# A change to a kernel

A Trainium2 kernel in raw Bass. Each change is traced through the code before it is run; then its result is given, and at the end why.

## The inputs

The reference program's inputs, by name, type and shape:

~~~text
x: float32 [6250, 256]
src: int32 [100000]
dst: int32 [100000]
edge_type_8: int32 [100000]
L0_gnn_W1: float32 [256, 128]
L0_gnn_b1: float32 [128]
L0_gnn_W2: float32 [128, 256]
L0_gnn_b2: float32 [256]
L0_ffn_router_w: float32 [8, 256]
L0_ffn_w1: float32 [8, 256, 256]
L0_ffn_b1: float32 [8, 256]
L0_ffn_w2: float32 [8, 256, 256]
L0_ffn_b2: float32 [8, 256]
L1_gnn_W: float32 [8, 256, 256]
L1_gnn_attn_src: float32 [8, 32]
L1_gnn_attn_dst: float32 [8, 32]
L1_ffn_Wr: float32 [256, 8]
L1_ffn_br: float32 [8]
L1_ffn_W1: float32 [8, 256, 512]
L1_ffn_b1: float32 [8, 512]
L1_ffn_W2: float32 [8, 512, 256]
L1_ffn_b2: float32 [8, 256]
L1_ffn_gamma: float32 [256]
L1_ffn_beta: float32 [256]
~~~

## The kernel

This version passes the check below. Parts that the changes do not touch are left out, as marked.

~~~python
from contextlib import ExitStack
import concourse.bass as bass
from concourse import mybir
ALU = mybir.AluOpType
ACT = mybir.ActivationFunctionType
F32 = mybir.dt.float32
BF16 = mybir.dt.bfloat16
I32 = mybir.dt.int32
AX = mybir.AxisListType.X
P = 128
NODES = 6250
D = 256
KD = D // P
HID = 128
EDGES = 100000
TYPES = 8
HEADS = 8
HD = D // HEADS
EXPERTS = 8
FF = 512
NT = -(-NODES // P)
NPAD = NT * P
ET = -(-EDGES // P)
STEPS = -(-(ET + NT - 1) // 16) * 16
ETP = ET + 2
SCH = -(-(STEPS + 8) // P)
PSTEPS = SCH * P
# ... lines 28 to 33 left out
ROW = D + HEADS
GT = 7
NG = NT // GT
GH = GT * P // 2
HW = HD + 1
SBS = 16
NSB = STEPS // SBS
RB = 3
LINK = P + 1
# ... lines 43 to 49 left out
        self.sem = ctx.enter_context(nc.semaphore(name))
        self.base = 0
    def lift(self, engine):
        engine.sem_inc(self.sem, 1)
        self.base = 1
    def after(self, n):
        self.base += n
class Tally:
    def __init__(self, engine, counts, start=0):
        self.engine, self.sem, self.start, self.base, self.n = engine, counts.sem, start, counts.base, 0
    def up(self):
        self.n += 1
        return 1
    def value(self):
        return self.base + self.start + self.n
def load_registers(engine, name, row, start, count, top=None):
    regs = [engine.alloc_register(f"{name}_{engine.engine.name}_{q}") for q in range(count)]
    engine.load(regs, row[0:1, bass.ds(start, count)])
    return regs if top is None else [engine.snap(r, min_val=0, max_val=top) for r in regs]
# ... lines 69 to 88 left out
def gnn_ffn_kernel(nc, x, src, dst, typ, src_e, dst_first, dst_firsts, g_w1, g_b1, g_w2, g_b2, m_rw, m_w1, m_b1,
# ... lines 90 to 92 left out
    def sb(name, shape, dt=F32, where=ctx):
        return where.enter_context(nc.sbuf_tensor(name, shape, dt))
    def sig(name):
        return Count(ctx, nc, name)
    with ctx:
        t_gcn = [nc.dram_tensor(f"t_gcn{k}", (NPAD, HID), F32, kind="Internal").ap() for k in range(2)]
        t_msg = nc.dram_tensor("t_msg", (NPAD * TYPES, ROW), F32, kind="Internal").ap()
        t_same = nc.dram_tensor("t_same", (PSTEPS, LINK), F32, kind="Internal").ap()
        t_same8 = nc.dram_tensor("t_same8", (PSTEPS // SBS, SBS, HEADS, LINK), F32, kind="Internal").ap()
        t_near = nc.dram_tensor("t_near", (PSTEPS // SBS, SBS * P), BF16, kind="Internal").ap()
# ... lines 103 to 109 left out
        big = sb("big", [P, NT * ROW])
# ... lines 111 to 115 left out
        through = sb("through", [1, PSTEPS])
# ... lines 117 to 119 left out
        iota = sb("iota", [P, P])
        ident = sb("ident", [P, P])
        iota8m = sb("iota8m", [P, 8])
        ones = sb("ones", [1, P])
        minus_p = sb("minus_p", [P, 1])
        dinv = sb("dinv", [P, NT])
# ... lines 126 to 131 left out
        ps = [psum[:, b, :] for b in range(8)]
        s_in = sig("s_in")
        s_out = sig("s_out")
        s_pool = sig("s_pool")
        s_dve = sig("s_dve")
        s_act = sig("s_act")
        s_pe = sig("s_pe")
        s_row = [sig(f"s_row{j}") for j in range(RB * SBS)]
        s_stage = sig("s_stage")
        s_used = sig("s_used")
        s_clear = sig("s_clear")
        s_hot = sig("s_hot")
        s_added = sig("s_added")
        s_ld = [sig(f"s_ld{j}") for j in range(4)]
        s_same = sig("s_same")
        s_a, s_b, s_c, s_d, s_e, s_f = (sig(f"s_{k}") for k in "abcdef")
        with nc.Block() as b:
            @b.vector
            def _(v):
                for s in (s_pool, s_dve, s_act, s_pe, s_stage, s_used, s_clear, s_hot, s_added, s_a, s_b, s_c, s_d, s_e, s_f):
                    s.lift(v)
        gcn_rows = ctx.enter_context(ExitStack())
        idx1 = sb("idx1", [P, ETP], I32, gcn_rows)
# ... lines 155 to 158 left out
        w1 = sb("w1", [P, KD, HID], F32, gcn_rows)
        b1 = sb("b1", [P, HID], F32, gcn_rows)
        b2 = sb("b2", [P, D], F32, gcn_rows)
        firsts_i = sb("firsts_i", [P, -(-ETP // P)], I32, gcn_rows)
        def build_hot(v, buf, start, ramp, n=8):
            return v.tensor_tensor(buf, dloc[:, bass.ds(start, n)].unsqueeze(2).to_broadcast([P, n, P]),
                                   ramp.unsqueeze(1).to_broadcast([P, n, P]), ALU.is_equal)
        with ExitStack() as ph:
            acc = big[:, 0:NT * HID].rearrange("p (n f) -> p n f", f=HID)
            wide_acc = big[:, 0:(NT + GROUP - 1) * HID].rearrange("p (n f) -> p n f", f=HID)
# ... lines 169 to 177 stand in the diff
            s_rows = s_row[SCH:SCH + NG]
# ... lines 179 to 186 stand in the diff
                step_i = sb("step_i", [P, SCH], I32, dg)
                nid_i = sb("nid_i", [P, NT], I32, dg)
                pcol = sb("pcol", [P, 1], F32, dg)
                stepf = sb("stepf", [P, SCH], F32, dg)
                krow = sb("krow", [1, ETP], F32, dg)
                kall = dloc[:, 0:ETP]
                tf = sb("tf", [P, SCH], F32, dg)
                ti = sb("ti", [P, SCH], I32, dg)
                nf = sb("nf", [P, SCH], F32, dg)
                n128 = sb("n128", [P, SCH], F32, dg)
                raw = [[sb(f"raw{k}_{c}", [P, P], I32, dg) for c in range(SCH)] for k in range(3)]
                rowf = [[sb(f"rowf{k}_{c}", [P, P], F32, dg) for c in range(2)] for k in range(6)]
# ... lines 199 to 234 stand in the diff
                    sp.wait_ge(s_same.sem, s_same.base + 32)
# ... lines 236 to 245 stand in the diff
                        g.wait_ge(s_tile.sem, s_tile.base + 2 * p + 2)
                        for n in range(p * GT, (p + 1) * GT):
# ... lines 248 to 278 stand in the diff
                        v.wait_ge(s_row[k].sem, s_row[k].base + 48)
                        if k >= 2:
                            v.wait_ge(s_act.sem, s_act.base + k - 1)
                        r, q = [raw[m][k][:] for m in range(3)], [rowf[m][k % 2][:] for m in range(6)]
                        v.tensor_scalar(q[0], r[0], n128[:, k:k + 1], None, ALU.add).then_inc(c.sem, c.up())
                        v.tensor_copy(q[1], r[0]).then_inc(c.sem, c.up())
                        v.tensor_copy(q[2], r[2]).then_inc(c.sem, c.up())
                        v.wait_ge(c.sem, c.value())
                        v.tensor_scalar(q[4], q[0], 0.0, None, ALU.is_ge).then_inc(c.sem, c.up())
                        v.wait_ge(c.sem, c.value())
                        v.scalar_tensor_tensor(q[4], q[0], float(P - 1), q[4], ALU.is_le, ALU.mult).then_inc(c.sem, c.up())
                        v.wait_ge(c.sem, c.value())
                        v.scalar_tensor_tensor(q[5], q[1], 1.0, q[4], ALU.add, ALU.mult).then_inc(c.sem, c.up())
                        v.wait_ge(c.sem, c.value())
                        v.scalar_tensor_tensor(near[:, k, :], q[0], 1.0, q[4], ALU.add, ALU.mult).then_inc(c.sem, c.up())
                        v.tensor_tensor(same[:, k, 1:P], q[5][:, 1:P], q[5][:, 0:P - 1], ALU.is_equal).then_inc(c.sem, c.up())
                        v.scalar_tensor_tensor(q[3], r[1], float(TYPES), r[2], ALU.mult, ALU.add).then_inc(c.sem, c.up())
                        v.wait_ge(c.sem, c.value())
# ... lines 297 to 360 stand in the diff
                    v.tensor_tensor(lntmp[:], me, mo, ALU.subtract).then_inc(c.sem, c.up())
                    v.tensor_tensor(rstd[:], ve, vo, ALU.add).then_inc(c.sem, c.up())
                    v.wait_ge(c.sem, c.value())
                    v.tensor_scalar(mean[:], mean[:], 0.5, None, ALU.mult).then_inc(c.sem, c.up())
# ... lines 365 to 367 left out
                    v.wait_ge(c.sem, c.value())
                    v.tensor_scalar(rstd[:], rstd[:], 1.0 / D, EPS, ALU.mult, ALU.add).then_inc(s_norm.sem, 1)
                    v.wait_ge(s_norm.sem, s_norm.base + 2)
# ... lines 371 to 405 stand in the diff
                        "p (h s) -> p h s", s=8)[:, :, 0]).then_inc(c.sem, c.up())
                    v.memset(big[:, NT * HID:(NT + GROUP - 1) * HID], 0.0).then_inc(c.sem, c.up())
                    v.wait_ge(s_act.sem, s_act.base + SCH)
                    v.tensor_scalar(past[:], slot[:], 911.0, None, ALU.mult).then_inc(c.sem, c.up())
                    v.tensor_scalar(fetch[:], slot[:].rearrange("p (q s) -> p q s", s=GROUP)[:, :, GROUP - 1], 3, None,
                                    ALU.arith_shift_right).then_inc(c.sem, c.up())
                    by_group = nrow[:].rearrange("p (q s) -> p q s", s=GROUP)
                    v.wait_ge(c.sem, c.value())
                    v.tensor_scalar(past[:], past[:], 16, None, ALU.arith_shift_right).then_inc(c.sem, c.up())
                    v.wait_ge(c.sem, c.value())
                    v.scalar_tensor_tensor(slot[:], past[:], -float(RING), slot[:], ALU.mult, ALU.add).then_inc(c.sem, c.up())
                    v.wait_ge(c.sem, c.value())
                    v.tensor_tensor(past[:].rearrange("p (q s) -> p q s", s=GROUP), by_group,
                                    by_group[:, :, 0:1].to_broadcast([1, PSTEPS // GROUP, GROUP]), ALU.subtract).then_inc(c.sem, c.up())
                    v.wait_ge(c.sem, c.value())
# ... lines 421 to 437 stand in the diff
                            t.wait_ge(s_act.sem, s_act.base + k)
                        for m in range(2):
                            t.transpose(ps[2][:, m * P:(m + 1) * P], rowf[2 * m][k % 2][:], ident[:])
                            t.transpose(ps[2][0:1, (m + 2) * P:(m + 3) * P], rowf[5][k % 2][:, m * (P - 1):m * (P - 1) + 1], ident[:])
                        t.transpose(ps[3][:, 0:P], rowf[3][k % 2][:], ident[:])
                        t.transpose(ps[3][0:1, 2 * P:3 * P], tf[:, k:k + 1], ident[:])
                        t.transpose(ps[3][0:1, P:2 * P], nf[:, k:k + 1], ident[:]).then_inc(s_pe.sem, 1)
# ... lines 445 to 451 left out
                    def project(n):
                        t.wait_ge(s_added.sem, s_added.base + n + 1)
                        if n >= 3:
                            t.wait_ge(s_e.sem, s_e.base + n - 2)
                        for k in range(KD):
                            m = t.matmul(ps[4 + n % 3][:, 0:HID], xnt[n % 4][:, k * P:(k + 1) * P], w1[:, k, :],
# ... lines 458 to 481 stand in the diff
                        a.wait_ge(s_pe.sem, s_pe.base + k + 2)
                        w = slice(k * P, (k + 1) * P)
                        for m, o in enumerate((dloc, typf)):
                            a.copy(o[:, w], ps[2][:, m * P:(m + 1) * P]).then_inc(s_b.sem, 1)
                        for m, o in enumerate((onward, through)):
                            a.copy(o[:, w], ps[2][0:1, (m + 2) * P:(m + 3) * P]).then_inc(s_b.sem, 1)
                        a.copy(slot[:, w], ps[3][0:1, 2 * P:3 * P]).then_inc(s_b.sem, 1)
                        a.copy(idx3[:, w], ps[3][:, 0:P]).then_inc(s_b.sem, 1)
# ... lines 490 to 495 stand in the diff
                        if n < NT:
                            a.wait_ge(s_hot.sem, s_hot.base + n + 1)
                            if n >= 4:
                                a.wait_ge(s_f.sem, s_f.base + n - 3)
# ... lines 500 to 519 stand in the diff
            s_act.after(SCH)
            s_b.after(7 * SCH)
# ... lines 522 to 535 stand in the diff
                with nc.Block() as b, ExitStack() as cv:
                    ring = sb(f"ring{conv}", [P, RING, HID], F32, cv)
                    def sums(q):
                        bank = 2 * (q % 2)
                        return psum[:, bank:bank + 2, :].rearrange("p b (r f) -> p (b r) f", f=HID)
                    @b.gpsimd
                    def _(g):
                        freed_to = g.alloc_register(f"freed{conv}")
                        freed_at = g.alloc_register(f"freed_at{conv}")
                        for p in range(HALVES):
# ... lines 546 to 550 left out
                            for j in range(min(8, ET - 8 * p)):
                                g.indirect_dma_start(out=ring[:, p % HALF_RING * 8 + j, :], out_offset=None, in_=t_gcn[conv],
                                                     in_offset=bass.IndirectOffsetOnAxis(ap=idx1[:, p * 8 + j:p * 8 + j + 1], axis=0)
                                                     ).then_inc(s_row[p % HALF_RING].sem, 16)
                    @b.sync
                    def _(sp):
                        for p in range(HALVES):
                            sp.wait_ge(s_row[p % HALF_RING].sem, s_row[p % HALF_RING].base + 128 * (p // HALF_RING) + 16 * min(8, ET - 8 * p))
                            sp.sem_inc(s_c.sem, 1)
                    def ended_by(q):
                        return 0 if q < HALVES else min(GROUP * q + GROUP - ETP + 1, NT)
                    @b.scalar
                    def _(a):
                        rows_of = t_gcn[1].rearrange("(n p) f -> p n f", p=P)
                        def store(q):
                            n = slice(ended_by(q - 1), ended_by(q))
# ... lines 567 to 650 left out
        with ExitStack() as mo:
# ... lines 652 to 657 left out
            with ExitStack() as ex:
# ... lines 659 to 664 left out
                with ExitStack() as ph:
# ... lines 666 to 698 left out
                    vector_steps = []
# ... lines 700 to 974 left out
                with ExitStack() as ph:
# ... lines 976 to 991 left out
                    vector_steps = []
# ... lines 993 to 995 left out
                    with nc.Block() as b:
# ... lines 997 to 1029 left out
                            def up(i):
                                batch(t, up_of, 1, i)
                                t.wait_ge(s_flat.sem, s_flat.base + i + 1)
                                if i >= 2:
                                    t.wait_ge(s_biased.sem, s_biased.base + i - 1)
                                e = t.snap(up_of[i % 8], min_val=0, max_val=EXPERTS - 1)
                                for k in range(KD):
                                    m = t.matmul(ps[2 + i % 2][:, 0:D], xt[i % 3][:, k * P:(k + 1) * P], w1[:, e, k, :],
                                                 start=(k == 0), stop=(k == KD - 1))
                                m.then_inc(s_up.sem, 1)
# ... lines 1040 to 1082 left out
                        def _(v):
# ... lines 1084 to 1086 left out
                            def bias(i):
# ... lines 1088 to 1155 left out
            with ExitStack() as ph:
# ... lines 1157 to 1162 left out
                rows = [sb(f"a_rows{k}", [P, TYPES, HEADS, HW], F32, ph) for k in range(2)]
                s_comb, s_eps, s_seen, s_spread, s_inv, s_norm = (sig(f"s_p_{k}") for k in ("comb", "eps", "seen", "spread", "inv", "norm"))
                s_turned, s_flat, s_wide, s_left, s_right, s_attn = (
# ... lines 1166 to 1290 left out
            acc = big[:].rearrange("p (n w) -> p n w", w=ROW)
            with ExitStack() as ph:
                ring = xs_ring[:].rearrange("p (s h c) -> p s h c", h=HEADS, c=HW)
                hot = [sb(f"a_hot{k}", [P, SBS, P], F32, ph) for k in range(2)]
                near = [sb(f"a_near{k}", [P, SBS * P], BF16, ph) for k in range(2)]
# ... lines 1296 to 1351 left out
                with nc.Block() as b:
# ... lines 1353 to 1363 left out
                    def _(sp):
# ... lines 1365 to 1368 left out
                        def nodes(n):
# ... lines 1370 to 1384 left out
                    def _(a):
# ... lines 1386 to 1403 left out
                        def tables(n):
                            if n >= 2:
                                a.wait_ge(s_chain.sem, chain(n - 2, "behind"))
                            at = slice(n * SBS, (n + 1) * SBS)
                            a.copy(thru[n % 2][:, :, 1:SBS + 1],
                                   through[:, at].unsqueeze(1).to_broadcast([1, HEADS, SBS])).then_inc(s_linked.sem, 1)
                            a.copy(onw[n % 2][:, :, 1:SBS + 1], onward[:, at].unsqueeze(1).to_broadcast([1, HEADS, SBS])).then_inc(s_linked.sem, 1)
                        for k in range(-1, NSB + 1):
# ... lines 1412 to 1415 left out
                                a.wait_ge(s_cross.sem, cross(k, "sum"))
# ... lines 1417 to 1423 left out
                                a.wait_ge(s_cross.sem, cross(k, "rows"))
# ... lines 1425 to 1430 left out
                            if 0 <= k < NSB:
                                a.wait_ge(s_chain.sem, chain(k, "fall"))
                                a.activation(fade[:], fade[:], ACT.Exp,
                                             scale=joined[0:1, k * SBS:k * SBS + 1]).then_inc(s_fade.sem, 1)
# ... lines 1435 to 1516 left out
                    def _(v):
# ... lines 1518 to 1543 left out
                                v.wait_ge(s_cross.sem, cross(n - 2, "sum"))
# ... lines 1545 to 1584 left out
                        def weigh(q):
                            n, h = divmod(q, 2)
                            v.wait_ge(s_soft.sem, s_soft.base + 2 * n + 1)
                            rows = ring[:, slots(n, h), :, 0:HD]
# ... lines 1589 to 1651 left out
        with ExitStack() as ph:
# ... lines 1653 to 1672 left out
            LAST = NODES - (NT - 1) * P
            s_div, s_res, s_var, s_root, s_ready, s_xn, s_turn, s_flat = (
                sig(f"s_t_{k}") for k in ("div", "res", "var", "root", "ready", "xn", "turn", "flat"))
            vector_steps = []
            with ExitStack() as nz, nc.Block() as b:
# ... lines 1678 to 1743 left out
                def _(a):
# ... lines 1745 to 1747 left out
                    def normalise(n):
# ... lines 1749 to 1751 left out
                        a.activation(xn[n % 4][:], xs[:, n, :], ACT.Identity, bias=shift[:, n:n + 1],
                                     scale=rstd[:, n:n + 1]).then_inc(s_xn.sem, 1)
# ... lines 1754 to 1766 left out
                def _(t):
# ... lines 1768 to 1774 left out
                    def feature_sums(n):
                        rows = P if n < NT - 1 else LAST
# ... lines 1777 to 1787 left out
            vector_steps = []
# ... lines 1789 to 1877 left out
            with nc.Block() as b:
# ... lines 1879 to 1898 left out
                def _(a):
                    with a.Fori(0, NG) as i:
                        for e in range(2):
                            for u in range(UE):
# ... lines 1903 to 1906 left out
                                a.activation(hid[0][:, f, q * GH:(q + 1) * GH], ps[u % 4][:, 0:GH], ACT.Gelu,
                                             bias=b1[e][:, f:f + 1]).then_inc(s_act.sem, 1)
# ... lines 1909 to 1971 left out
def kernel(x, src, dst, edge_type_8, L0_gnn_W1, L0_gnn_b1, L0_gnn_W2, L0_gnn_b2, L0_ffn_router_w,
# ... lines 1973 to 1991 left out
        "src_e": tiles(src, 0).T,
# ... lines 1993 to 2010 left out
    for name, a in arrays.items():
        a = np.ascontiguousarray(a)
        feeds[f"in_{name}"] = a
        args.append(nc.dram_tensor(f"in_{name}", a.shape, mybir.dt.from_np(a.dtype), kind="ExternalInput").ap())
# ... lines 2015 to 2018 left out
~~~

## The check

Each version is built for the chip and then run in the instruction-level simulator with its race detector on. The run must end, and the outputs must be finite and agree with the reference within bounds. A version can fail by a data race, a semaphore race, a deadlock, NaN or inf, wrong values, a read of memory that it has not written, or a refusal by the build. The simulator fills memory that was never written with NaN and refuses most reads of bytes that still belong to an earlier tile.

## Change 1, to the kernel above

~~~diff
--- before.py
+++ after.py
@@ -169,9 +169,10 @@
             hot_at = (NT + GROUP - 1) * HID
             hot = [big[:, hot_at + k * 8 * P:hot_at + (k + 1) * 8 * P].rearrange("p (s e) -> p s e", e=P) for k in range(2)]
             xn, xnt = ([big[:, hot_at + k * D:hot_at + (k + 1) * D] for k in range(m, m + 4)] for m in (0, 4))
-            kcmp = big[:, hot_at:hot_at + SCH * ETP].rearrange("p (c e) -> p c e", e=ETP)
+            kcmp = big[:, hot_at + 8 * D:hot_at + 8 * D + 4 * ETP].rearrange("p (c e) -> p c e", e=ETP)
             GW = GT * P
             FT = -(-ETP // P)
+            prev = big[:, hot_at + 8 * D + 4 * ETP:hot_at + 8 * D + 4 * ETP + 2 * P].rearrange("p (k e) -> p k e", e=P)
             tile_i = past[:, 0:ETP]
             first_i = nrow[:, 0:ETP]
             nodes_i = idx3[:, 0:GW]
@@ -179,8 +180,18 @@
             s_counted, s_tile, s_norm, s_deg, s_wide = s_row[37:42]
             s_got = [s_ld[1]] + s_row[42:48]
             vector_steps = []
-            EARLY = 3
-            late = {3 + GT * (p - EARLY): p for p in range(EARLY, NG)}
+            s_begun = s_clear
+            EARLY = 5
+            EARLY_COUNTS = {0: 1, 2: 2, 5: 3}
+            LATE_AT = EARLY * FT - 1
+            SCALED = 5
+            TABLES = {30 + 3 * k: k for k in range(SCH)}
+            LASTS = {max(0, 6 * p - 5): p for p in range(NG)}
+            SCALES = {36 + 2 * g: g for g in range(SCALED)}
+            def on_vector(p, f):
+                return p == 0 and f % 2 == 0
+            def begun_by(i, vector):
+                return sum(on_vector(k // FT, k % FT) == vector for k in range(i + 1))
             with ExitStack() as dg, nc.Block() as b:
                 iota_i = sb("iota_i", [P, P], I32, dg)
                 pcol_i = sb("pcol_i", [P, 1], I32, dg)
@@ -199,36 +210,41 @@
                 same = sb("same", [P, SCH, LINK], F32, dg)
                 near = sb("near", [P, SCH, P], BF16, dg)
                 deg = sb("deg", [P, NT], F32, dg)
-                first = sb("first", [P, FT], F32, dg)
+                first = sb("first", [P, NG, FT], F32, dg)
                 nodes_f = sb("nodes", [P, GW], F32, dg)
                 nodes = nodes_f[:]
                 nid = sb("nid", [P, NT], F32, dg)
                 began = [sb(f"began{k}", [P, GW], BF16, dg) for k in range(4)]
+                found = sb("found", [P, GT, P], BF16, dg)
                 ones_b = sb("ones_b", [P, 1], BF16, dg)
+                halves_b = sb("halves_b", [P, 1], BF16, dg)
                 zeros_b = sb("zeros_b", [1, P], BF16, dg)
                 tile_of = sb("tile_of", [P, NT], I32, dg)
                 rows = sb("rows", [P, NT, P], I32, dg)
                 below = sb("below", [P, 2, NT + 1], F32, dg)
-                prev = sb("prev", [P, 2, P], F32, dg)
                 @b.sync
                 def _(sp):
+                    sp.dma_start(firsts_i[:], dst_firsts).then_inc(s_ld[3].sem, 16)
                     sp.dma_start(first_i, dst_first).then_inc(s_ld[2].sem, 16)
-                    sp.dma_start(firsts_i[:], dst_firsts).then_inc(s_ld[3].sem, 16)
                     xr = x.rearrange("(n p) f -> p n f", p=P)
                     for g in range(NG):
                         sp.dma_start(xs[:, g * GT:(g + 1) * GT, :], xr[:, g * GT:(g + 1) * GT, :]).then_inc(s_got[g].sem, 16)
-                    sp.dma_start(idx1[:], src_e).then_inc(s_ld[0].sem, 16)
                     sp.dma_start(w1[:], g_w1.rearrange("(k p) f -> p k f", p=P)).then_inc(s_in.sem, 16)
                     sp.dma_start(gw2[:], g_w2).then_inc(s_in.sem, 16)
                     sp.dma_start(b1[:], g_b1.to_broadcast([P, HID])).then_inc(s_in.sem, 16)
                     sp.dma_start(b2[:], g_b2.to_broadcast([P, D])).then_inc(s_in.sem, 16)
-                    sp.wait_ge(s_d.sem, s_d.base + SCH)
-                    sp.dma_start(t_same.rearrange("(c p) e -> p c e", p=P), same[:]).then_inc(s_same.sem, 16)
-                    sp.dma_start(t_near.rearrange("b (j e) -> (b j) e", e=P).rearrange("(c p) e -> p c e", p=P), near[:]).then_inc(s_same.sem, 16)
+                    sp.dma_start(idx1[:], src_e).then_inc(s_ld[0].sem, 16)
                     rows_of = t_gcn[0].rearrange("(n p) f -> p n f", p=P)
                     for g in range(NG):
                         n = slice(g * GT, (g + 1) * GT)
-                        sp.wait_ge(s_wide.sem, s_wide.base + g + 1)
+                        if g == NG - 1:
+                            sp.wait_ge(s_d.sem, s_d.base + SCH)
+                            sp.dma_start(t_same.rearrange("(c p) e -> p c e", p=P), same[:]).then_inc(s_same.sem, 16)
+                            sp.dma_start(t_near.rearrange("b (j e) -> (b j) e", e=P).rearrange("(c p) e -> p c e", p=P), near[:]).then_inc(s_same.sem, 16)
+                        if g < SCALED:
+                            sp.wait_ge(s_wide.sem, s_wide.base + g + 1)
+                        else:
+                            sp.wait_ge(s_e.sem, s_e.base + (g + 1) * GT)
                         sp.dma_start(rows_of[:, n, :], acc[:, n, :]).then_inc(s_out.sem, 16)
                     sp.wait_ge(s_ld[0].sem, s_ld[0].base + 16)
                     sp.wait_ge(s_in.sem, s_in.base + 64)
@@ -236,10 +252,10 @@
                     sp.wait_ge(s_out.sem, s_out.base + 16 * NG)
                 @b.gpsimd
                 def _(g):
+                    g.iota(nodes_i, [[1, GW]], base=0, channel_multiplier=0).then_inc(s_pool.sem, 1)
+                    g.iota(tile_i, [[1, ETP]], base=0, channel_multiplier=0).then_inc(s_pool.sem, 1)
                     g.iota(iota_i[:], [[1, P]], base=0, channel_multiplier=0).then_inc(s_pool.sem, 1)
                     g.iota(pcol_i[:], [[0, 1]], base=0, channel_multiplier=1).then_inc(s_pool.sem, 1)
-                    g.iota(nodes_i, [[1, GW]], base=0, channel_multiplier=0).then_inc(s_pool.sem, 1)
-                    g.iota(tile_i, [[1, ETP]], base=0, channel_multiplier=0).then_inc(s_pool.sem, 1)
                     g.iota(step_i[:], [[P, SCH]], base=0, channel_multiplier=1).then_inc(s_pool.sem, 1)
                     g.iota(nid_i[:], [[P, NT]], base=0, channel_multiplier=1).then_inc(s_pool.sem, 1)
                     def last_rows(p):
@@ -248,31 +264,30 @@
                             g.indirect_dma_start(out=rows[:, n, :], out_offset=None, in_=dst,
                                                  in_offset=bass.IndirectOffsetOnAxis(ap=tile_of[:, n:n + 1], axis=0)
                                                  ).then_inc(s_rows[p].sem, 16)
-                    last_rows(0)
+                    for p in range(NG):
+                        last_rows(p)
                     g.wait_ge(s_c.sem, s_c.base + 4)
                     for c in range(SCH):
                         for k, a in enumerate((dst, src, typ)):
                             g.indirect_dma_start(out=raw[k][c][:], out_offset=None, in_=a,
                                                  in_offset=bass.IndirectOffsetOnAxis(ap=ti[:, c:c + 1], axis=0)
                                                  ).then_inc(s_row[c].sem, 16)
-                    for p in range(1, NG):
-                        last_rows(p)
                 @b.vector
                 def _(v):
                     c = Tally(v, s_dve)
                     def begin(p):
+                        v.wait_ge(s_stage.sem, s_stage.base + p + 1)
                         for f in range(FT):
                             i = p * FT + f
-                            if i >= 4:
-                                v.wait_ge(s_counted.sem, s_counted.base + i - 3)
-                            v.tensor_scalar(began[i % 4][:], nodes, first[:, f:f + 1], None, ALU.is_ge).then_inc(s_a.sem, 1)
-                        v.wait_ge(s_a.sem, s_a.base + p * FT + FT)
-                        v.tensor_scalar(first[:], first[:], -float(GW), None, ALU.add).then_inc(s_stage.sem, 1)
-                        v.wait_ge(s_stage.sem, s_stage.base + p + 2)
+                            if on_vector(p, f):
+                                if i >= 4:
+                                    v.wait_ge(s_counted.sem, s_counted.base + i - 3)
+                                v.tensor_scalar(began[i % 4][:], nodes, first[:, p, f:f + 1], None, ALU.is_ge).then_inc(s_a.sem, 1)
                     def count(p):
                         w = slice(p * GT + 1, p * GT + 1 + GT)
                         v.wait_ge(s_counted.sem, s_counted.base + p * FT + FT)
-                        v.tensor_scalar(below[:, 0, w], ps[7][:, 0:GT], -1.0, 0.0, ALU.add, ALU.max).then_inc(s_tile.sem, 1)
+                        by_act = sum(not on_vector(p, f) for f in range(FT))
+                        v.tensor_scalar(below[:, 0, w], ps[7][:, 0:GT], by_act * P / 2 - 1.0, 0.0, ALU.add, ALU.max).then_inc(s_tile.sem, 1)
                         v.wait_ge(s_tile.sem, s_tile.base + 2 * p + 1)
                         v.tensor_copy(tile_of[:, p * GT:(p + 1) * GT], below[:, 0, w]).then_inc(s_tile.sem, 1)
                     def tables(k):
@@ -297,64 +312,74 @@
                         v.sem_inc(s_d.sem, 1)
                     def last_ones(p):
                         w = slice(p * GT, (p + 1) * GT)
-                        found = began[p % 4][:].rearrange("p (n e) -> p n e", e=P)
+                        hit = found[:]
+                        v.wait_ge(c.sem, c.value())
                         v.wait_ge(s_rows[p].sem, s_rows[p].base + 16 * GT)
-                        v.tensor_tensor(found, rows[:, w, :], nid[:, w].unsqueeze(2).to_broadcast([P, GT, P]), ALU.is_le).then_inc(c.sem, c.up())
-                        v.wait_ge(c.sem, c.value())
-                        v.tensor_reduce(below[:, 1, p * GT + 1:p * GT + 1 + GT], found, AX, ALU.add).then_inc(c.sem, c.up())
+                        v.tensor_tensor(hit, rows[:, w, :], nid[:, w].unsqueeze(2).to_broadcast([P, GT, P]), ALU.is_le).then_inc(c.sem, c.up())
+                        v.wait_ge(c.sem, c.value())
+                        v.tensor_reduce(below[:, 1, p * GT + 1:p * GT + 1 + GT], hit, AX, ALU.add).then_inc(c.sem, c.up())
+                    v.memset(ones_b[:], 1.0).then_inc(c.sem, c.up())
+                    v.memset(halves_b[:], -0.5).then_inc(c.sem, c.up())
+                    v.memset(zeros_b[:], 0.0).then_inc(c.sem, c.up())
+                    v.wait_ge(s_pool.sem, s_pool.base + 1)
+                    v.tensor_copy(nodes, nodes_i).then_inc(c.sem, c.up())
+                    v.wait_ge(s_ld[3].sem, s_ld[3].base + 16)
+                    v.tensor_scalar(first[:, 0, :], firsts_i[:], -0.5, None, ALU.add).then_inc(s_stage.sem, 1)
+                    v.wait_ge(c.sem, c.value())
+                    vector_steps.append(c.n)
+                    begin(0)
+                    for p in range(1, NG):
+                        v.tensor_scalar(first[:, p, :], firsts_i[:], -0.5 - p * GW, None, ALU.add).then_inc(s_stage.sem, 1)
+                    v.wait_ge(s_ld[2].sem, s_ld[2].base + 16)
+                    v.tensor_scalar(first_i, first_i, 7, None, ALU.arith_shift_right).then_inc(c.sem, c.up())
                     v.wait_ge(s_pool.sem, s_pool.base + 6)
-                    v.tensor_copy(nodes, nodes_i).then_inc(c.sem, c.up())
                     v.tensor_copy(krow[:], tile_i).then_inc(c.sem, c.up())
+                    v.wait_ge(c.sem, c.value())
+                    v.tensor_scalar(first_i, first_i, float(NT - 1), None, ALU.min).then_inc(c.sem, c.up())
+                    v.memset(below[:, :, 0:1], 0.0).then_inc(c.sem, c.up())
+                    v.wait_ge(c.sem, c.value())
+                    count(0)
+                    v.tensor_tensor(krow[:], krow[:], first_i, ALU.add).then_inc(c.sem, c.up())
+                    v.memset(ones[:], 1.0).then_inc(c.sem, c.up())
+                    v.wait_ge(c.sem, c.value())
+                    vector_steps.append(c.n)
                     v.tensor_copy(iota[:], iota_i[:]).then_inc(c.sem, c.up())
                     v.tensor_copy(pcol[:], pcol_i[:]).then_inc(c.sem, c.up())
                     v.tensor_copy(stepf[:], step_i[:]).then_inc(c.sem, c.up())
                     v.tensor_copy(nid[:], nid_i[:]).then_inc(c.sem, c.up())
-                    v.memset(ones[:], 1.0).then_inc(c.sem, c.up())
-                    v.memset(ones_b[:], 1.0).then_inc(c.sem, c.up())
-                    v.memset(zeros_b[:], 0.0).then_inc(c.sem, c.up())
                     v.memset(same[:, :, 0:1], 1.0).then_inc(s_c.sem, 1)
                     v.memset(same[:, :, P:LINK], 1.0).then_inc(s_c.sem, 1)
-                    v.memset(below[:, :, 0:1], 0.0).then_inc(c.sem, c.up())
-                    v.memset(prev[:], 0.0).then_inc(c.sem, c.up())
-                    v.wait_ge(s_ld[2].sem, s_ld[2].base + 16)
-                    v.tensor_scalar(first_i, first_i, 7, None, ALU.arith_shift_right).then_inc(c.sem, c.up())
+                    v.memset(prev, 0.0).then_inc(c.sem, c.up())
                     v.wait_ge(c.sem, c.value())
                     v.tensor_scalar(ident[:], iota[:], pcol[:, 0:1], None, ALU.is_equal).then_inc(c.sem, c.up())
                     v.tensor_scalar(iota8m[:], iota[:, 0:8], -8.0, None, ALU.add).then_inc(c.sem, c.up())
                     v.tensor_scalar(minus_p[:], pcol[:], -1.0, -1.0, ALU.mult, ALU.add).then_inc(s_c.sem, 1)
-                    v.tensor_scalar(first_i, first_i, float(NT - 1), None, ALU.min).then_inc(c.sem, c.up())
-                    v.wait_ge(c.sem, c.value())
-                    v.tensor_tensor(krow[:], krow[:], first_i, ALU.add).then_inc(c.sem, c.up())
+                    v.wait_ge(c.sem, c.value())
                     v.tensor_copy(prev[:, 0, 1:P], ident[:, 0:P - 1]).then_inc(c.sem, c.up())
                     v.tensor_copy(prev[:, 1, 0:1], ident[:, P - 1:P]).then_inc(c.sem, c.up())
-                    v.wait_ge(s_ld[3].sem, s_ld[3].base + 16)
-                    v.tensor_copy(first[:], firsts_i[:]).then_inc(s_stage.sem, 1)
-                    v.wait_ge(c.sem, c.value())
-                    v.wait_ge(s_stage.sem, s_stage.base + 1)
-                    vector_steps.append(c.n)
-                    begin(0)
                     v.wait_ge(s_pe.sem, s_pe.base + 1)
                     v.tensor_copy(kall[:, 0:392], ps[0][:, 0:392]).then_inc(c.sem, c.up())
                     v.tensor_copy(kall[:, 392:ETP], ps[1][:, 0:ETP - 392]).then_inc(c.sem, c.up())
                     v.wait_ge(c.sem, c.value())
-                    count(0)
-                    for k in range(SCH):
-                        v.tensor_scalar(kcmp[:, k, :], kall, stepf[:, k:k + 1], None, ALU.is_le).then_inc(c.sem, c.up())
-                    v.wait_ge(c.sem, c.value())
-                    v.tensor_reduce(tf[:], kcmp[:, :, 1:ETP], AX, ALU.add).then_inc(c.sem, c.up())
-                    v.wait_ge(c.sem, c.value())
-                    v.tensor_tensor(nf[:], stepf[:], tf[:], ALU.subtract).then_inc(c.sem, c.up())
-                    v.tensor_copy(ti[:], tf[:]).then_inc(c.sem, c.up())
-                    v.wait_ge(c.sem, c.value())
-                    v.tensor_scalar(n128[:], nf[:], -float(P), None, ALU.mult).then_inc(s_c.sem, 1)
-                    v.wait_ge(s_c.sem, s_c.base + 4)
-                    for p in range(1, EARLY):
-                        begin(p)
-                        count(p)
+                    vector_steps.append(c.n)
+                    def steps_past(k):
+                        if k >= 4:
+                            v.wait_ge(c.sem, c.value())
+                        v.tensor_scalar(kcmp[:, k % 4, 1:ETP], kall[:, 1:ETP], stepf[:, k:k + 1], 0.0, ALU.is_le, ALU.add,
+                                        accum_out=tf[:, k:k + 1]).then_inc(c.sem, c.up())
+                    def step_rows():
+                        v.wait_ge(c.sem, c.value())
+                        v.tensor_tensor(nf[:], stepf[:], tf[:], ALU.subtract).then_inc(c.sem, c.up())
+                        v.tensor_copy(ti[:], tf[:]).then_inc(c.sem, c.up())
+                        v.wait_ge(c.sem, c.value())
+                        v.tensor_scalar(n128[:], nf[:], -float(P), None, ALU.mult).then_inc(s_c.sem, 1)
+                        v.wait_ge(s_c.sem, s_c.base + 4)
                     for g in range(NG):
                         v.wait_ge(s_got[g].sem, s_got[g].base + 16)
                         for n in range(g * GT, (g + 1) * GT):
                             v.bn_stats(bn6[:, n, :], xs[:, n, :]).then_inc(c.sem, c.up())
+                        if g in EARLY_COUNTS:
+                            count(EARLY_COUNTS[g])
                     v.wait_ge(c.sem, c.value())
                     me, mo, ve, vo = (bn6[:, :, k] for k in (1, 4, 2, 5))
                     v.tensor_tensor(mean[:], me, mo, ALU.add).then_inc(c.sem, c.up())
@@ -371,35 +396,44 @@
                     v.reciprocal(rstd[:], rstd[:]).then_inc(c.sem, c.up())
                     v.wait_ge(c.sem, c.value())
                     for n in range(NT):
-                        if n % GT == 0:
-                            tables(n // GT)
+                        if n in TABLES:
+                            tables(TABLES[n])
                         if n >= 4:
                             v.wait_ge(s_hot.sem, s_hot.base + n - 3)
                         v.tensor_scalar(xn[n % 4], xs[:, n, :], mean[:, n:n + 1], rstd[:, n:n + 1],
                                         ALU.subtract, ALU.mult).then_inc(s_used.sem, 1)
-                        if n in late:
-                            begin(late[n])
-                        if n - 2 in late:
-                            count(late[n - 2])
-                        if n >= NT - 3 * NG + 1 and (NT - 1 - n) % 3 == 0:
-                            last_ones((n - NT + 3 * NG - 1) // 3)
-                    v.wait_ge(c.sem, c.value())
-                    v.sem_inc(s_deg.sem, 1)
-                    v.wait_ge(s_deg.sem, s_deg.base + 2)
-                    v.tensor_tensor(below[:, :, 1:NT + 1], below[:, :, 1:NT + 1],
-                                    ps[2][:, 0:2 * NT].rearrange("p (k n) -> p k n", k=2), ALU.subtract).then_inc(c.sem, c.up())
-                    v.wait_ge(c.sem, c.value())
-                    v.scalar_tensor_tensor(deg[:], below[:, 0, 1:NT + 1], float(P), below[:, 1, 1:NT + 1], ALU.mult, ALU.add).then_inc(c.sem, c.up())
-                    v.wait_ge(c.sem, c.value())
-                    v.tensor_scalar(deg[:], deg[:], 1.0, None, ALU.add).then_inc(s_deg.sem, 1)
-                    v.wait_ge(s_deg.sem, s_deg.base + 4)
-                    v.reciprocal(dinv[:], deg[:]).then_inc(c.sem, c.up())
+                        if n == 1:
+                            count(EARLY - 1)
+                        if 2 <= n < 2 + SCH:
+                            steps_past(n - 2)
+                        if n == 2 + SCH:
+                            step_rows()
+                        if n in (10, 17):
+                            count(EARLY + (n - 10) // GT)
+                        if n in LASTS:
+                            last_ones(LASTS[n])
+                        if n == 31:
+                            v.wait_ge(c.sem, c.value())
+                            v.sem_inc(s_deg.sem, 1)
+                        if n == 33:
+                            v.wait_ge(s_deg.sem, s_deg.base + 2)
+                            v.tensor_tensor(below[:, :, 1:NT + 1], below[:, :, 1:NT + 1],
+                                            ps[7][:, 0:2 * NT].rearrange("p (k n) -> p k n", k=2), ALU.subtract).then_inc(c.sem, c.up())
+                            v.wait_ge(c.sem, c.value())
+                            v.scalar_tensor_tensor(deg[:], below[:, 0, 1:NT + 1], float(P), below[:, 1, 1:NT + 1], ALU.mult, ALU.add).then_inc(c.sem, c.up())
+                            v.wait_ge(c.sem, c.value())
+                            v.tensor_scalar(deg[:], deg[:], 1.0, None, ALU.add).then_inc(s_deg.sem, 1)
+                        if n == 35:
+                            v.wait_ge(s_deg.sem, s_deg.base + 4)
+                            v.reciprocal(dinv[:], deg[:]).then_inc(s_deg.sem, 1)
+                            v.wait_ge(s_deg.sem, s_deg.base + 5)
+                        if n in SCALES:
+                            g = SCALES[n]
+                            w = slice(g * GT, (g + 1) * GT)
+                            v.wait_ge(s_e.sem, s_e.base + (g + 1) * GT)
+                            v.tensor_tensor(acc[:, w, :], acc[:, w, :], dinv[:, w].unsqueeze(2).to_broadcast([P, GT, HID]), ALU.mult).then_inc(s_wide.sem, 1)
                     v.tensor_tensor(ps[7][:, 0:P], iota[:], iota[:], ALU.max).then_inc(c.sem, c.up())
                     v.wait_ge(c.sem, c.value())
-                    v.wait_ge(s_e.sem, s_e.base + NT)
-                    for g in range(NG):
-                        n = slice(g * GT, (g + 1) * GT)
-                        v.tensor_tensor(acc[:, n, :], acc[:, n, :], dinv[:, n].unsqueeze(2).to_broadcast([P, GT, HID]), ALU.mult).then_inc(s_wide.sem, 1)
                     v.memset(zero_sum[:], 0.0).then_inc(c.sem, c.up())
                     v.memset(freed[:, 0:HALF_RING - 1], 0).then_inc(c.sem, c.up())
                     v.tensor_copy(freed[:, HALF_RING - 1:HALVES], krow[:, 0:(HALVES - HALF_RING + 1) * 8].rearrange(
@@ -421,17 +455,22 @@
                     vector_steps.append(c.n)
                 @b.tensor
                 def _(t):
-                    def tiles_begun(p):
-                        if p >= 1:
-                            t.wait_ge(s_tile.sem, s_tile.base + 2 * (p - 1) + 1)
-                        t.matmul(ps[7][:, 0:GT], zeros_b[0:1, :], zeros_b[0:1, 0:GT], start=True, stop=False, skip_group_check=True)
-                        for f in range(FT):
-                            i = p * FT + f
-                            t.wait_ge(s_a.sem, s_a.base + i + 1)
-                            for j in range(GT):
-                                m = t.matmul(ps[7][:, j:j + 1], began[i % 4][:, j * P:(j + 1) * P], ones_b[:],
-                                             start=False, stop=f == FT - 1, skip_group_check=True)
-                            m.then_inc(s_counted.sem, 1)
+                    def tiles_begun(i):
+                        p, f = divmod(i, FT)
+                        if f == 0:
+                            if p >= 1:
+                                t.wait_ge(s_tile.sem, s_tile.base + 2 * (p - 1) + 1)
+                            t.matmul(ps[7][:, 0:GT], zeros_b[0:1, :], zeros_b[0:1, 0:GT], start=True, stop=False, skip_group_check=True)
+                        if on_vector(p, f):
+                            t.wait_ge(s_a.sem, s_a.base + begun_by(i, True))
+                            weight = ones_b
+                        else:
+                            t.wait_ge(s_begun.sem, s_begun.base + begun_by(i, False))
+                            weight = halves_b
+                        for j in range(GT):
+                            m = t.matmul(ps[7][:, j:j + 1], began[i % 4][:, j * P:(j + 1) * P], weight[:],
+                                         start=False, stop=f == FT - 1, skip_group_check=True)
+                        m.then_inc(s_counted.sem, 1)
                     def turn_tables(k):
                         t.wait_ge(s_d.sem, s_d.base + k + 1)
                         if k >= 1:
@@ -458,24 +497,29 @@
                                          start=(k == 0), stop=(k == KD - 1))
                         m.then_inc(s_f.sem, 1)
                     t.wait_ge(s_dve.sem, s_dve.base + vector_steps[0])
+                    for i in range(FT):
+                        tiles_begun(i)
+                    t.wait_ge(s_dve.sem, s_dve.base + vector_steps[1])
                     t.matmul(ps[0][:, 0:392], ones[0:1, :], krow[0:1, 0:392], start=True, stop=True)
                     t.matmul(ps[1][:, 0:ETP - 392], ones[0:1, :], krow[0:1, 392:ETP], start=True, stop=True).then_inc(s_pe.sem, 1)
-                    for p in range(EARLY):
-                        tiles_begun(p)
+                    for i in range(FT, EARLY * FT):
+                        tiles_begun(i)
                     t.wait_ge(s_in.sem, s_in.base + 64)
+                    t.wait_ge(s_dve.sem, s_dve.base + vector_steps[2])
                     for n in range(NT + 2):
-                        if n < NT and n % GT == 0:
-                            turn_tables(n // GT)
+                        if n in TABLES:
+                            turn_tables(TABLES[n])
                         if n < NT:
                             turn(n)
                         if n >= 2:
                             project(n - 2)
-                        if n in late:
-                            tiles_begun(late[n])
-                    t.wait_ge(s_deg.sem, s_deg.base + 1)
-                    for k, lo in ((0, 1), (1, 0)):
-                        m = t.matmul(ps[2][:, 0:2 * NT], prev[:, k, :], below[:, :, lo:lo + NT], start=(k == 0), stop=(k == 1))
-                    m.then_inc(s_deg.sem, 1)
+                        if n >= 2 and n + LATE_AT - 1 < NG * FT:
+                            tiles_begun(n + LATE_AT - 1)
+                        if n == 30:
+                            t.wait_ge(s_deg.sem, s_deg.base + 1)
+                            for k, lo in ((0, 1), (1, 0)):
+                                m = t.matmul(ps[7][:, 0:2 * NT], prev[:, k, :], below[:, :, lo:lo + NT], start=(k == 0), stop=(k == 1))
+                            m.then_inc(s_deg.sem, 1)
                 @b.scalar
                 def _(a):
                     def keep_tables(k):
@@ -490,6 +534,18 @@
                         a.copy(nrow[:, w], ps[3][0:1, P:2 * P]).then_inc(s_b.sem, 1)
                         a.wait_ge(s_b.sem, s_b.base + 7 * (k + 1))
                         a.sem_inc(s_act.sem, 1)
+                    def begin(i):
+                        p, f = divmod(i, FT)
+                        if on_vector(p, f):
+                            return
+                        if f == 0 or p == 0:
+                            a.wait_ge(s_stage.sem, s_stage.base + p + 1)
+                        if i >= 4:
+                            a.wait_ge(s_counted.sem, s_counted.base + i - 3)
+                        a.activation(began[i % 4][:], nodes, ACT.Sign, bias=first[:, p, f:f + 1], scale=-1.0).then_inc(s_begun.sem, 1)
+                    a.wait_ge(s_dve.sem, s_dve.base + vector_steps[0])
+                    for i in range(EARLY * FT):
+                        begin(i)
                     a.wait_ge(s_norm.sem, s_norm.base + 1)
                     a.activation(rstd[:], rstd[:], ACT.Sqrt).then_inc(s_norm.sem, 1)
                     for n in range(NT + 2):
@@ -500,20 +556,29 @@
                             a.copy(xnt[n % 4], ps[n % 2][:, 0:D]).then_inc(s_added.sem, 1)
                         if n >= 2:
                             a.wait_ge(s_f.sem, s_f.base + n - 1)
-                            a.copy(acc[:, n - 2, :], ps[4 + (n - 2) % 3][:, 0:HID]).then_inc(s_e.sem, 1)
-                        if n % GT == 2:
-                            keep_tables(n // GT)
-                    a.wait_ge(s_deg.sem, s_deg.base + 3)
-                    a.activation(deg[:], deg[:], ACT.Sqrt).then_inc(s_deg.sem, 1)
+                            if n - 2 < SCALED * GT:
+                                a.copy(acc[:, n - 2, :], ps[4 + (n - 2) % 3][:, 0:HID]).then_inc(s_e.sem, 1)
+                            else:
+                                a.wait_ge(s_deg.sem, s_deg.base + 5)
+                                a.activation(acc[:, n - 2, :], ps[4 + (n - 2) % 3][:, 0:HID], ACT.Copy,
+                                             scale=dinv[:, n - 2:n - 1]).then_inc(s_e.sem, 1)
+                        if n >= 1 and n + LATE_AT < NG * FT:
+                            begin(n + LATE_AT)
+                        if n == 32:
+                            a.wait_ge(s_deg.sem, s_deg.base + 3)
+                            a.activation(deg[:], deg[:], ACT.Sqrt).then_inc(s_deg.sem, 1)
+                        if n - 2 in TABLES:
+                            keep_tables(TABLES[n - 2])
             s_ld[0].after(16)
             s_ld[2].after(16)
             s_ld[3].after(16)
             s_in.after(64)
             s_pool.after(6)
             s_c.after(4)
-            s_dve.after(vector_steps[1])
-            s_a.after(NG * FT)
-            s_stage.after(1 + NG)
+            s_dve.after(vector_steps[3])
+            s_a.after(begun_by(NG * FT - 1, True))
+            s_begun.after(begun_by(NG * FT - 1, False))
+            s_stage.after(NG)
             s_counted.after(NG * FT)
             s_tile.after(2 * NG)
             s_d.after(SCH)
@@ -522,14 +587,14 @@
             s_pe.after(1 + SCH)
             s_same.after(32)
             s_out.after(16 * NG)
-            s_wide.after(NG)
+            s_wide.after(SCALED)
             for k in range(SCH):
                 s_row[k].after(48)
             for g in range(NG):
                 s_got[g].after(16)
                 s_rows[g].after(16 * GT)
             s_norm.after(2)
-            s_deg.after(4)
+            s_deg.after(5)
             for k in (s_used, s_hot, s_added, s_f, s_e):
                 k.after(NT)
             for conv in range(2):
~~~

### Trace

1. The hunks, in order.
 - `kcmp` shrinks to four rows of ETP at `hot_at + 8 * D`; `prev` moves into `big` behind it.
 - Constants: EARLY 5, LATE_AT, TABLES, LASTS, SCALES, `on_vector`, `begun_by`; `s_begun` is `s_clear`.
 - SBUF: `first` becomes [P, NG, FT]; `found` and `halves_b` are added; the `prev` tensor goes.
 - sync: DMA order; stores wait on `s_wide` or `s_e`; the `t_same` store moves to the last group.
 - gpsimd: iota order; all `last_rows` come before the raw gathers.
 - vector: `begin` keeps p = 0, even f; `count` adds an offset; the counts, `steps_past`, tables and degree work spread over the loops.
 - tensor: `tiles_begun(i)` one at a time; the `prev` matmul goes to ps[7] at n = 30.
 - scalar: Sign activations fill `began`; acc rows from 35 are scaled by `dinv`; Sqrt at n = 32.
 - Block end: the `after` totals.

2. Constants: NT = 49, NG = 7, GT = 7, ETP = 784, FT = 7, SCH = 7, GW = 896, LATE_AT = 34. `big` has 49 * 264 = 12936 columns. Does the new layout overrun it? GROUP is in left-out lines, but the old `kcmp` ended at hot_at + 5488 and the new `prev` ends at hot_at + 2048 + 3136 + 256 = hot_at + 5440. It ends lower than what already fitted. `xn` and `xnt` take hot_at to hot_at + 2048, so neither meets `kcmp` or `prev`.

3. SBUF growth: `first` +168 bytes, `found` 1792, `halves_b` a few, minus 1024 for `prev`: about 1 KiB per partition. The total cannot be formed from the printed lines.

4. Does Sign give the same count? The activation computes sign(first − 0.5 − p·896 − node): −1 when begun, +1 when not, never 0, since the operands differ by a half. With weight −0.5 each partition gives +0.5 or −0.5, so a chunk gives begun − 64. `by_act * P / 2 - 1.0` restores it: 3·64 − 1 for p = 0, 7·64 − 1 afterwards. The vector form `nodes >= first - 0.5` equals the old integer test. Halves are exact in bf16, and PSUM accumulates in fp32.

5. Start-up: vector stages `first[:, 0]` (`s_stage` +1), then writes began 0, 2, 4, 6. Trip 4 waits `s_counted` 1 and trip 6 waits 3. Scalar writes 1, 3, 5 after `vector_steps[0]` (four increments: ones, halves, zeros, nodes) and `s_stage` 1. Tensor waits `s_a` 1, `s_begun` 1, `s_a` 2 and so on, per `begun_by`. Does vector stall for chunk 1? Scalar needs nothing later from vector, so tensor reaches 3 and vector resumes. Each later `first[:, p]` raises `s_stage` to p + 1, which scalar awaits at f == 0.

6. Slot reuse, began[0]: vector i = 0 and 4, scalar i = 8. Scalar waits `s_counted` 5, so tensor has finished i = 4, itself ordered after the vector write by `s_a`. At i = 48 scalar waits 45. Both cross-engine WAR and WAW close on the `s_counted` wait.

7. Bank 7 across p: tensor at i = 7, 14, 21, 28, 35, 42 waits `s_tile` 1, 3, 5, 7, 9, 11. The counts come before the statistics (0), at g = 0, 2, 5, and at n = 1, 10, 17. i = 35 runs at tensor n = 2 and needs count(4) at vector n = 1, which needs `s_counted` 35, reached before tensor's loop. i = 42 runs at tensor n = 9 and needs count(5) at vector n = 10, which needs chunk 41 from tensor n = 8 and `s_hot` 7. Count(6) at n = 17 needs chunk 48 from tensor n = 15, filled by scalar at n = 14. No cycle.

8. `last_ones(p)` falls at n = 0, 1, 7, 13, 19, 25, 31; each count(p) precedes it, so `last_rows` has its `s_tile` 2p + 2. `found` is rewritten only after `v.wait_ge(c.sem, c.value())`. The raw gathers wait for count(6) and `s_c` 4 (two memsets, `minus_p`, `n128` at n = 9). Vector does not need raw data until n = 30.

9. Degree chain: vector n = 31 raises `s_deg` to 1 after its `c` wait; tensor, held at n = 30, raises it to 2; vector n = 33 reads ps[7] and raises 3; scalar n = 32 raises 4; vector n = 35 raises 5. Could tensor's stall at n = 30 block vector? Vector n = 31 needs `s_hot` 28, i.e. turn(27), and `tables(0)` needs only its gather. Could scalar's stall at n = 32 block vector n = 33? `tables(1)` has no `s_act` wait and xn(33) needs `s_hot` 30. The body of `turn` is left out; the printed waits contain no cycle.

10. Tables: tensor at n = 33 waits `s_act` 1 from `keep_tables(0)`, which scalar reaches after Sqrt at n = 32. Vector n = 36 waits `s_act` 1, n = 39 waits 2 (scalar n = 35), and n = 48 waits 5 (scalar n = 44). The last `keep_tables(6)` is at scalar n = 50, inside `range(NT + 2)`. `dloc` holds `kall` until vector n = 8, long before scalar overwrites it, with `s_d` and `s_pe` between.

11. ps[7] reuse by `prev`: the last chunk was read by count(6), whose read precedes `s_deg` 1. `start=(k == 0)` clears the bank's bits; the Trainium skill's PSUM page says that such a first matmul clears the whole 2 KiB bank, and no other group is open there. Vector's final write to ps[7] follows `s_deg` 2. The krow banks 0 and 1 pass to `turn` behind `vector_steps[2]`, counted after vector's copies.

12. `steps_past`: op1 add with 0.0 gives the sum over 1:ETP under either reading of the accumulator operator. Row k % 4 is rewritten for k ≥ 4 after a `c` wait, and `tf` is read after another.

13. Removed `s_e` NT wait: who relied on it? Groups 0 to 4 now wait `s_e` 7 to 35 at n = 36 to 44; rows 35 to 48 are scaled by scalar after `s_deg` 5, and sync waits `s_e` 42 and 49. Vector's later memset starts at NT * HID, outside acc. The Copy activation takes a per-partition scale; the Trainium skill lists per-partition scale as an operand of ACTIVATE. Both paths give acc · dinv.

14. Early `s_pool` 1: the first iota is `nodes_i`, and the Trainium skill has completion of a Pool instruction wait for all eight cores with data landed, so that wait covers it. The other iotas are read only after `s_pool` 6.

15. Totals: `s_a` 4, `s_begun` 45, `s_stage` 7, `s_deg` 5, `s_wide` 5, `s_dve` at `vector_steps[3]` (fourth append). All match the increments.

16. No fault was found. The riskiest access is tensor's `prev` matmul into ps[7], closed by `t.wait_ge(s_deg.sem, s_deg.base + 1)`. Residual risk lies in unseen space, the hidden `turn`, and builder handling of the accumulator and Copy scale. The forecast is a pass.

Verdict before the run: it passes the check (chance of passing: 80 in 100).

### Result

The version passed the check. It also gave the right result on a Trainium2 chip.

## Why change 1 passed

A near version failed with a data race:

~~~text
RaceCondition: Single-core race (core 0)
WRITE(big) without proper synchronization with prior op WRITE(big) which is DVE instruction #110, but this WRITE is only synchronized with DVE instructions through #109.
Prior Instruction I-496 : DVE TensorScalarPtr out=[dt.float32@big_set+9217:[[12936, 128], [1, 783]], dt.float32@tf_set:[[7, 128], [1, 1]]] in=[dt.float32@dloc_set+1:[[896, 128], [1, 783]], dt.float32@stepf_set:[[7, 128], [1, 1]], 0] op0=AluOpType.is_le reverse0=False op1=AluOpType.add reverse1=False apply_transpose=False is_tensor_scalar_addr=False is_scalar_tensor_tensor=False is_tensor_tensor_scan=False negate_second_output=False  update:S[s_dve]++1
[cut]
~~~

From that version to this one:

~~~diff
--- before.py
+++ after.py
@@ -181,5 +181,5 @@
             s_got = [s_ld[1]] + s_row[42:48]
             vector_steps = []
-            s_begun = s_row[14]
+            s_begun = s_clear
             EARLY = 5
             EARLY_COUNTS = {0: 1, 2: 2, 5: 3}
@@ -314,4 +314,5 @@
                         w = slice(p * GT, (p + 1) * GT)
                         hit = found[:]
+                        v.wait_ge(c.sem, c.value())
                         v.wait_ge(s_rows[p].sem, s_rows[p].base + 16 * GT)
                         v.tensor_tensor(hit, rows[:, w, :], nid[:, w].unsqueeze(2).to_broadcast([P, GT, P]), ALU.is_le).then_inc(c.sem, c.up())
@@ -363,4 +364,6 @@
                     vector_steps.append(c.n)
                     def steps_past(k):
+                        if k >= 4:
+                            v.wait_ge(c.sem, c.value())
                         v.tensor_scalar(kcmp[:, k % 4, 1:ETP], kall[:, 1:ETP], stepf[:, k:k + 1], 0.0, ALU.is_le, ALU.add,
                                         accum_out=tf[:, k:k + 1]).then_inc(c.sem, c.up())
~~~

The weakest place is the four-row `kcmp`. Seven `steps_past` trips share it through `k % 4`, so trip 4 rewrites row 0, while the old kernel gave each k its own row and needed no guard. Here `if k >= 4:` with `v.wait_ge(c.sem, c.value())` makes trips 4 to 6 wait for every counted Vector instruction before the rewrite, and the tf sums are read after the wait in `step_rows`.

The near version lacked that guard. Its message names the prior write as a `tensor_scalar` writing 783 columns of `big` at 9217 and accumulating into the first column of `tf`: that is `steps_past(0)`. With `hot_at` = 7168 (56 * 128), row 0 begins at 9216, so `1:ETP` begins at 9217. The later write is cut; it is likely `steps_past(4)` at n = 6.

The gap of one instruction fits: the `s_hot` wait at n = 6 reaches at most turn(2), hence likely xn(2), issued just before `steps_past(0)`. The deciding rule comes from the message: a write needs its own ordering with the prior write, though both are Vector instructions. A skill page likewise says that DRAIN does not make a same-engine read-after-write safe; it does not speak of write after write.

The trace in hindsight. The forecast was right. Step 12 decided it: "Row k % 4 is rewritten for k ≥ 4 after a `c` wait", though step 16 ranked the `prev` matmul as riskiest. Recounted: kcmp rows 0 to 3 serve k = 0 to 6; `prev` ends at hot_at + 5440, which is 12608 of 12936 with the offset in the message; `s_begun` is 45, `s_a` 4, `s_deg` 5; the last `keep_tables` is at n = 50.

Steps 9 and 16 rested on the left-out body of `turn`, step 2 did without the left-out GROUP (the message's offset gives 8), and step 3 could not total the space. The result settles space, the build's acceptance of the accumulator and of the Copy scale, and the absence of a deadlock in this run. The chip result was also right.

To carry over. When a scratch buffer shrinks from one row per trip to a modulo ring, find the first trip that reuses a row and check for a wait covering the earlier write to it, even when one engine issues both.
